# Masked attention, top-4 routed dense experts and a gated feed-forward layer

A Trainium2 kernel in raw Bass, and a series of changes to it. Each change is traced through the code, then its result is given.

The kernel runs attention, expert routing, dense experts and a gated feed-forward block, each in its own function with its own buffers and semaphores. Attention and the feed-forward block walk the tokens in units of 256 and 512 through two-deep buffers indexed by `b`, while every engine runs its own `step` program. Each shared buffer is guarded by a counting semaphore: a producer increments it on completion, and a consumer waits for a count computed from the unit number. In `norm_and_route` and `dense_experts` the vector engine forms a chain of 17 `link` instructions per pass, counted on `vc`, and the scalar and tensor engines wait for particular links. Most matrix operands are split into high and low parts, and three partial products are accumulated in PSUM.

## The inputs

The reference program's inputs, by name, type and shape:

~~~text
x: float32 [16, 256, 256]
ctx_1024: float32 [16, 256, 256]
mask_1x1xSxS2_if1: int32 [1, 1, 256, 256]
L0_xattn_Wq: float32 [256, 256]
L0_xattn_bq: float32 [256]
L0_xattn_Wk: float32 [256, 256]
L0_xattn_bk: float32 [256]
L0_xattn_Wv: float32 [256, 256]
L0_xattn_bv: float32 [256]
L0_xattn_Wo: float32 [256, 256]
L0_xattn_bo: float32 [256]
L0_ffn_router_w: float32 [256, 16]
L0_ffn_router_b: float32 [16]
L0_ffn_gate_up_proj: float32 [16, 256, 512]
L0_ffn_gate_up_bias: float32 [16, 512]
L0_ffn_down_proj: float32 [16, 256, 256]
L0_ffn_down_bias: float32 [16, 256]
L1_xattn_Wq: float32 [256, 256]
L1_xattn_bq: float32 [256]
L1_xattn_Wk: float32 [256, 256]
L1_xattn_bk: float32 [256]
L1_xattn_Wv: float32 [256, 256]
L1_xattn_bv: float32 [256]
L1_xattn_Wo: float32 [256, 256]
L1_xattn_bo: float32 [256]
L1_ffn_w_gate: int32 [768, 256]
L1_ffn_w_up: int32 [768, 256]
L1_ffn_w_down: int32 [256, 768]
~~~

## The kernel

This version passes the check below. Parts that the changes do not touch are left out, as marked.

~~~python
from contextlib import ExitStack
import numpy as np
import concourse.bass as bass
from concourse import mybir
ALU = mybir.AluOpType
ACT = mybir.ActivationFunctionType
F32 = mybir.dt.float32
F32R = mybir.dt.float32r
F16 = mybir.dt.float16
BF16 = mybir.dt.bfloat16
I32 = mybir.dt.int32
U32 = mybir.dt.uint32
AX_X = mybir.AxisListType.X
P = 128
D = 256
KC = D // P
TOKENS = 4096
H = 16
E = 16
DH = D // H
UNIT = 256
UNITS = TOKENS // UNIT
QT = UNIT // P
EPS = 1e-5
MSTEP = 32768.0
MASKED = 65280.0 * MSTEP
CREDIT = 16
def attention(nc, tag, x_in, x_out, ctx_t, w, mask_q, mask_k):
    with ExitStack() as ctx:
        def sb(name, shape, dt=F32):
            return ctx.enter_context(nc.sbuf_tensor(f"{tag}_{name}", shape, dt))
        def sem(name):
            return ctx.enter_context(nc.semaphore(f"{tag}_{name}"))
        ps_s = ctx.enter_context(nc.psum_tensor(f"{tag}_ps_s", [P, 2, QT, UNIT], F32))
        ps_t = ctx.enter_context(nc.psum_tensor(f"{tag}_ps_t", [P, 2, QT, UNIT], F32))
        ps_o = ctx.enter_context(nc.psum_tensor(f"{tag}_ps_o", [P, 2, 2, UNIT], F32))
        ps_a = ctx.enter_context(nc.psum_tensor(f"{tag}_ps_a", [P, 2, UNIT], F32))
        ps_b = ctx.enter_context(nc.psum_tensor(f"{tag}_ps_b", [P, 2, UNIT], F32))
# ... lines 39 to 79 left out
        const_ready = sem("const_ready")
        gp = sem("gp_setup")
        apart = sem("apart")
        with nc.Block() as block:
            @block.sync
            def _(sp):
                sp.dma_start(bq[:], w["bq"]).then_inc(const_loaded, 16)
                sp.dma_start(bk[:], w["bk"]).then_inc(const_loaded, 16)
                sp.dma_start(bv[:], w["bv"].partition_broadcast(P)).then_inc(const_loaded, 16)
                sp.dma_start(bo[:], w["bo"].partition_broadcast(P)).then_inc(const_loaded, 16)
                sp.dma_start(mraw[:, 0], mask_q).then_inc(const_loaded, 16)
                sp.dma_start(mraw[:, 1], mask_k).then_inc(const_loaded, 16)
                for n, name in enumerate(("wq", "wk", "wv", "wo")):
                    if n:
                        sp.wait_ge(w_used, n)
                    sp.dma_start(w_raw[:, 0:4 if name == "wo" else 2, :], w[name]).then_inc(w_loaded, 16)
            @block.gpsimd
            def _(pool):
                nc.gpsimd.memset(ident[:], 0.0).then_inc(gp, 1)
                nc.gpsimd.memset(ident16[:], 0.0).then_inc(gp, 1)
                nc.gpsimd.memset(v1[:], 1.0).then_inc(gp, 1)
                nc.gpsimd.memset(half[:], -0.5).then_inc(gp, 1)
                pool.wait_ge(gp, 4)
                for m in (ident, ident16):
                    nc.gpsimd.affine_select(out=m[:], in_=m[:], compare_op=ALU.not_equal, fill=1.0, base=0,
                                            pattern=[[-1, P]], channel_multiplier=1).then_inc(gp, 1)
            @block.vector
            def _(dve):
                for top in (32, 96):
                    nc.vector.memset(ks[top:top + 32], -MSTEP)
                done = 0
                for n, (name, dst) in enumerate((("wq", wq), ("wk", wk), ("wv", wv), ("wo", wo))):
                    c = 4 if name == "wo" else 2
                    dve.wait_ge(w_loaded, 16 * (n + 1))
                    if name == "wq":
                        nc.vector.tensor_scalar(w_raw[:, 0:c], w_raw[:, 0:c], DH ** -0.5, None, ALU.mult).then_inc(const_ready, 1)
                        done += 1
                        dve.wait_ge(const_ready, done)
                    nc.vector.tensor_copy(dst[:, 0], w_raw[:, 0:c]).then_inc(const_ready, 1)
                    done += 1
                    dve.wait_ge(const_ready, done)
                    nc.vector.tensor_tensor(dst[:, 1], w_raw[:, 0:c], dst[:, 0].bitcast(F32), ALU.subtract).then_inc(w_used, 1)
                dve.wait_ge(const_loaded, 96)
                nc.vector.tensor_scalar(bq[:], bq[:], DH ** -0.5, None, ALU.mult)
                nc.vector.tensor_scalar(mbias[:], mraw[:], 0.0, -MASKED, ALU.is_equal, ALU.mult)
# ... lines 125 to 136 left out
        ahi_done = sem("ahi_done"); alo_done = sem("alo_done"); wo_done = sem("wo_done"); y_done = sem("y_done")
        stored = [sem("stored0"), sem("stored1")]
        counters = {
            "act": [xhi_done, qh_done, kh_done, mh_done, exp_done, ahi_done],
# ... lines 141 to 145 left out
        def run_units(eng, step):
            step(-2, 0, False, False, True)
            step(-1, 1, False, True, True)
            with eng.Fori(0, UNITS // 2 - 1) as r:
                step(r * 2, 0, True, True, True)
                step(r * 2 + 1, 1, True, True, True)
            step(UNITS - 2, 0, True, True, False)
            step(UNITS - 1, 1, True, False, False)
        def start(eng, sems):
            for s in sems:
                eng.sem_inc(s, CREDIT)
        with nc.Block() as block:
            @block.sync
            def _(sp):
                def load(u, b):
                    sp.wait_ge(xn_done, c1 + 2 * (u - 1))
                    sp.wait_ge(xbo_done, c1 + u - 1)
                    for q, view in enumerate(x_in(u)):
                        sp.dma_start(xin[:, b, q], view).then_inc(x_loaded[b], 16)
                    sp.wait_ge(clo_done, c1 + u - 1)
                    sp.sem_inc(apart, 1)
                    sp.dma_start(cin[:, b], ctx_t(u)).then_inc(ctx_loaded[b], 16)
                def step(u, b, t, s, p):
                    if not s and not t:
                        load(0, 0)
                        load(1, 1)
                    if s:
                        for i, done in ((0, mh_done), (1, ml_done)):
                            sp.wait_ge(done, c1 + u + 2)
                            for par in range(2):
                                row = 64 * par + 48 + i
                                sp.dma_start(qs[row:row + 1, 1 - b], mt[8 * par:8 * par + 8, i, :]).then_inc(m_stacked, 16)
                    if p:
                        if t:
                            sp.wait_ge(st_done, c1 + 16 * u + 16)
                            sp.sem_inc(apart, 1)
                        for dst, stacked, hi, lo, hi_done, lo_done, order in (
                                (qs, qs_stacked, 0, 1, qh_done, ql_done, (0, 2, 1)),
                                (ks, ks_stacked, 2, 3, kh_done, kl_done, (0, 1, 2))):
                            parts = (hi, lo, hi) if dst is qs else (hi, hi, lo)
                            sp.wait_ge(hi_done, c1 + u + 3)
                            for n in order:
                                if parts[n] == lo:
                                    sp.wait_ge(lo_done, c1 + u + 3)
                                for par in range(2):
                                    row = 64 * par + 16 * n
                                    sp.dma_start(dst[row:row + 16, b].rearrange("d (j m) t -> d j (m t)", m=2),
                                                 nat[64 * par:64 * par + 64, parts[n]].rearrange("p m t -> p (m t)")
                                                 ).then_inc(stacked, 16)
                        if not isinstance(u, int) or u + 4 < UNITS:
                            load(u + 4, b)
                    if t:
                        sp.wait_ge(y_done, c1 + u + 1)
                        for q, view in enumerate(x_out(u)):
                            sp.dma_start(view, yout[:, b, q]).then_inc(stored[b], 16)
                for b in range(2):
                    sp.sem_inc(stored[b], 16)
                step(-2, 0, False, False, True)
                step(-1, 1, False, True, True)
                with sp.Fori(0, UNITS // 2 - 2) as r:
                    step(r * 2, 0, True, True, True)
                    step(r * 2 + 1, 1, True, True, True)
                step(UNITS - 4, 0, True, True, True)
                step(UNITS - 3, 1, True, True, True)
                step(UNITS - 2, 0, True, True, False)
                step(UNITS - 1, 1, True, False, False)
                for b in range(2):
                    sp.wait_ge(stored[b], 16 + 32 * (UNITS // 2))
            @block.gpsimd
            def _(pool):
                start(pool, counters["pool"])
                def step(u, b, t, s, p):
                    if not p:
                        return
                    n = u + 2
                    pool.wait_ge(mv_done, c1 + 2 * n + 2)
                    pool.wait_ge(xn_done, c1 + 2 * n)
                    pool.sem_inc(apart, 1)
                    nc.gpsimd.tensor_scalar(rstd[:], mv[:, :, 1], EPS, None, ALU.add).then_inc(rs1, 1)
                    pool.wait_ge(rs1, c1 + n + 1)
                    nc.gpsimd.tensor_tensor(rstd[:], rstd[:], half[:], ALU.pow).then_inc(rstd_done, 1)
                    pool.wait_ge(ctx_loaded[b], (n - b) * 8 + 16)
                    pool.wait_ge(v_done, c1 + n - 1)
                    pool.sem_inc(apart, 1)
                    nc.gpsimd.tensor_copy(chi[:, b], cin[:, b]).then_inc(chi_done, 1)
                    pool.wait_ge(chi_done, c1 + n + 1)
                    nc.gpsimd.tensor_tensor(clo[:, b], cin[:, b], chi[:, b].bitcast(F32), ALU.subtract).then_inc(clo_done, 1)
                    pool.wait_ge(x_loaded[b], (n - b) * 16 + 32)
                    pool.wait_ge(y_done, c1 + n - 1)
                    for q in range(QT):
                        last = nc.gpsimd.tensor_tensor(xbo[:, b, q], xin[:, b, q], bo[:], ALU.add)
                    last.then_inc(xbo_done, 1)
                run_units(pool, step)
            @block.scalar
            def _(act):
# ... lines 241 to 282 left out
            def _(dve):
                start(dve, counters["dve"])
                def step(u, b, t, s, p):
                    n = u + 2
                    def norm_a(g):
                        dve.wait_ge(pv_done, c1 + 16 * u + 8 * g + 8)
                        dve.wait_ge(recs_done, c1 + 2 * u + g)
                        nc.vector.reciprocal(rec[:], ps_o[:, g]).then_inc(rec_done, 1)
                    def norm_b(g):
                        dve.wait_ge(rec_done, c1 + 2 * u + g + 1)
                        dve.wait_ge(an_done, c1 + 2 * u + g)
                        dve.sem_inc(apart, 1)
                        nc.vector.stream_shuffle(recs[:], rec[:], [16 + i % 16 for i in range(32)]).then_inc(recs_done, 1)
                        dve.wait_ge(recs_done, c1 + 2 * u + g + 1)
                        dve.wait_ge(ahi_done, c1 + 2 * u + g)
                        dve.wait_ge(alo_done, c1 + 2 * u + g)
                        nc.vector.tensor_tensor(an[:], ps_o[:, g], recs[:], ALU.mult).then_inc(an_done, 1)
                    def part_low(g):
                        dve.wait_ge(ahi_done, c1 + 2 * u + g + 1)
                        nc.vector.tensor_tensor(alo[:, 2 * g:2 * g + 2], an[:], ahi[:, 2 * g:2 * g + 2].bitcast(F32),
                                                ALU.subtract).then_inc(alo_done, 1)
                    for h in range(H):
                        if s:
                            dve.wait_ge(s_done, c1 + 16 * (u + 1) + h + 1)
                            if h == 0:
                                dve.wait_ge(mtr_done, c1 + u + 1)
                            nc.vector.reduce_max(mx[:, :, 8 * (h % 2) + h // 2], ps_s[:, h % 2], AX_X).then_inc(max_done, 1)
                        if p and h == 1:
                            dve.wait_ge(x_loaded[b], (n - b) * 16 + 32)
                            for q in range(QT):
                                nc.vector.bn_stats(stats[:, q], xin[:, b, q]).then_inc(stats_done, 1)
                            for q in range(QT):
                                dve.wait_ge(stats_done, c1 + 2 * n + 1 + q)
                                dve.wait_ge(rstd_done, c1 + n)
                                dve.sem_inc(apart, 1)
                                nc.vector.bn_aggr(mv[:, q], stats[:, q]).then_inc(mv_done, 1)
                        if p and h == 4:
                            dve.wait_ge(rstd_done, c1 + n + 1)
                            dve.wait_ge(xt_done, c1 + n)
                            for q in range(QT):
                                nc.vector.tensor_scalar(xn[:, q], xin[:, b, q], mv[:, q, 0:1], rstd[:, q:q + 1],
                                                        ALU.subtract, ALU.mult).then_inc(xn_done, 1)
                        if p and h == 9:
                            dve.wait_ge(xhi_done, c1 + n + 1)
                            dve.wait_ge(q_done, c1 + n)
                            nc.vector.tensor_tensor(xlo[:], ps_a[:], xhi[:].bitcast(F32), ALU.subtract).then_inc(xlo_done, 1)
# ... lines 329 to 356 left out
                            dve.wait_ge(pv_done, c1 + 16 * u + 16)
                        for q in range(QT):
                            last = nc.vector.tensor_tensor(v1[:, b, q, :, 0:DH],
                                                           ps_a[:, q].rearrange("p (h d) -> p h d", d=DH),
                                                           bv[:].rearrange("p (h d) -> p h d", d=DH), ALU.add)
                        last.then_inc(v1_done, 1)
                    if t:
                        dve.wait_ge(wo_done, c1 + u + 1)
                        dve.wait_ge(xbo_done, c1 + u + 1)
                        if isinstance(u, int):
                            if u >= 2:
                                dve.wait_ge(stored[b], 16 + 32 * (u // 2))
                        else:
                            dve.wait_ge(stored[b], 16 + (u - b) * 16)
                        nc.vector.tensor_tensor(yout[:, b], ps_b[:], xbo[:, b], ALU.add).then_inc(y_done, 1)
                run_units(dve, step)
            @block.tensor
            def _(pe):
                start(pe, counters["pe"])
                def three(out, pairs):
                    ops = [(x, y) for ah, al, bh, bl in pairs for x, y in ((ah, bh), (ah, bl), (al, bh))]
                    for i, (x, y) in enumerate(ops):
                        last = nc.tensor.matmul(out, x, y, start=i == 0, stop=i == len(ops) - 1)
                    return last
                def step(u, b, t, s, p):
# ... lines 382 to 461 left out
def norm_and_route(nc, x_in, w, xt_hi, xt_lo, xres, scores):
    with ExitStack() as ctx:
        def sb(name, shape, dt=F32):
            return ctx.enter_context(nc.sbuf_tensor(f"rt_{name}", shape, dt))
        def sem(name):
            return ctx.enter_context(nc.semaphore(f"rt_{name}"))
        T = TOKENS // P
        ps_x = ctx.enter_context(nc.psum_tensor("rt_ps_x", [P, 2, 512], F32))
        ps_l = ctx.enter_context(nc.psum_tensor("rt_ps_l", [P, 2, 512], F32))
# ... lines 471 to 480 left out
        part = sb("part", [P, 4, E])
        loaded = sem("loaded"); gp = sem("gp"); apart = sem("apart"); vc = sem("vc"); rs = sem("rs"); xt_done = sem("xt_done")
        hi_done = sem("hi_done"); xtc = sem("xtc"); lg_done = sem("lg_done"); e_done = sem("e_done"); ran = sem("ran")
        mvd = sem("mvd")
        with nc.Block() as block:
            @block.sync
            def _(sp):
                sp.dma_start(rw[:], w["router_w"].rearrange("(c p) n -> p c n", p=P)).then_inc(loaded, 16)
                sp.dma_start(rb[:], w["router_b"].partition_broadcast(P)).then_inc(loaded, 16)
                sp.dma_start(xres[:], x_in.rearrange("(t p) d -> p t d", p=P)).then_inc(loaded, 16)
            @block.gpsimd
            def _(pool):
                nc.gpsimd.memset(ident[:], 0.0).then_inc(gp, 1)
                nc.gpsimd.memset(half[:], -0.5).then_inc(gp, 1)
                nc.gpsimd.iota(iota[:], [[1, E]], base=0, channel_multiplier=0, allow_small_or_imprecise_dtypes=True).then_inc(gp, 1)
                pool.wait_ge(gp, 3)
                nc.gpsimd.affine_select(out=ident[:], in_=ident[:], compare_op=ALU.not_equal, fill=1.0, base=0,
                                        pattern=[[-1, P]], channel_multiplier=1).then_inc(gp, 1)
                with pool.Fori(0, T) as i:
                    pool.wait_ge(mvd, i + 1)
                    pool.sem_inc(apart, 1)
                    nc.gpsimd.tensor_scalar(rstd[:], mv[:, 1:2], EPS, None, ALU.add).then_inc(rs, 1)
                    pool.wait_ge(rs, i * 2 + 1)
                    nc.gpsimd.tensor_tensor(rstd[:], rstd[:], half[:], ALU.pow).then_inc(rs, 1)
            NV = 17
            @block.vector
            def _(dve):
                dve.wait_ge(loaded, 48)
                dve.wait_ge(gp, 4)
                with dve.Fori(0, T) as i:
                    cnt = [0]
                    def link(ins):
                        cnt[0] += 1
                        ins.then_inc(vc, 1)
                        dve.wait_ge(vc, i * NV + cnt[0])
                    link(nc.vector.bn_stats(stats[:], xres[:, i, :]))
                    dve.sem_inc(apart, 1)
                    nc.vector.bn_aggr(mv[:], stats[:]).then_inc(mvd, 1)
                    dve.wait_ge(rs, i * 2 + 2)
                    link(nc.vector.tensor_scalar(xn[:], xres[:, i, :], mv[:, 0:1], rstd[:], ALU.subtract, ALU.mult))
                    dve.wait_ge(xt_done, i + 1)
                    link(nc.vector.tensor_copy(xt[:], ps_x[:, 0, 0:256].rearrange("p (c t) -> p c t", c=KC)))
                    dve.wait_ge(hi_done, i + 1)
                    link(nc.vector.tensor_tensor(xt_lo[:, :, bass.ds(i * P, P)], xt[:], xt_hi[:, :, bass.ds(i * P, P)], ALU.subtract))
                    dve.wait_ge(lg_done, i + 1)
                    link(nc.vector.tensor_tensor(logits[:], ps_l[:, 0, 0:E], rb[:], ALU.add))
                    dve.sem_inc(apart, 1)
                    link(nc.vector.max(best[:], logits[:]))
                    dve.sem_inc(apart, 1)
                    link(nc.vector.max_index(which[:], best[:], logits[:]))
                    link(nc.vector.tensor_copy(whichf[:], which[:]))
                    link(nc.vector.tensor_scalar(neg[:], best[:, 0:1], -1.0, None, ALU.mult))
                    dve.wait_ge(e_done, i + 1)
                    link(nc.vector.reciprocal(rtot[:], total[:]))
                    link(nc.vector.tensor_scalar(wexp[:], wexp[:], rtot[:], None, ALU.mult))
                    for k in range(4):
                        link(nc.vector.tensor_scalar(part[:, k], iota[:], whichf[:, k:k + 1], wexp[:, k:k + 1], ALU.is_equal, ALU.mult))
                    link(nc.vector.tensor_tensor(part[:, 0:2], part[:, 0:2], part[:, 2:4], ALU.add))
                    link(nc.vector.tensor_tensor(scores[:, i, :], part[:, 0], part[:, 1], ALU.add))
                    assert cnt[0] == NV, cnt
            @block.scalar
            def _(act):
                with act.Fori(0, T) as i:
                    act.wait_ge(vc, i * NV + 3)
                    nc.scalar.copy(xt_hi[:, :, bass.ds(i * P, P)], xt[:]).then_inc(hi_done, 1)
                    act.wait_ge(vc, i * NV + 9)
                    nc.scalar.activation(wexp[:], best[:, 0:4], ACT.Exp, bias=neg[:], accum_out=total[:]).then_inc(e_done, 1)
            @block.tensor
            def _(pe):
                pe.wait_ge(loaded, 48)
                pe.wait_ge(gp, 4)
                with pe.Fori(0, T) as i:
                    pe.wait_ge(vc, i * NV + 2)
                    for c in range(KC):
                        last = nc.tensor.transpose(ps_x[:, 0, c * P:c * P + P], xn[:, c * P:c * P + P], ident[:])
                    last.then_inc(xt_done, 1)
                    pe.wait_ge(vc, i * NV + 3)
                    for c in range(KC):
                        last = nc.tensor.matmul(ps_l[:, 0, 0:E], xt[:, c], rw[:, c], start=c == 0, stop=c == KC - 1)
                    last.then_inc(lg_done, 1)
                    pe.wait_ge(vc, i * NV + 5)
def dense_experts(nc, x_out, w, xt_hi, xt_lo, xres, scores):
    I2 = 256
    G = 8
    WS = 64.0
    with ExitStack() as ctx:
        def sb(name, shape, dt=F32):
            return ctx.enter_context(nc.sbuf_tensor(f"de_{name}", shape, dt))
        def sem(name):
            return ctx.enter_context(nc.semaphore(f"de_{name}"))
        ps_g = ctx.enter_context(nc.psum_tensor("de_ps_g", [P, 4, 512], F32))
        ps_y = ctx.enter_context(nc.psum_tensor("de_ps_y", [P, 4, 512], F32))
# ... lines 573 to 576 left out
        gb = sb("gb", [P, 4]); db = sb("db", [P, 256])
        g1 = sb("g1", [P, 2, 512]); u1 = sb("u1", [P, 2, 512]); sg = sb("sg", [P, 2, 512])
        ahi = sb("ahi", [P, 2, 512], F16); alo = sb("alo", [P, 2, 512], F16)
        yt = sb("yt", [P, 4, 256])
        apart = sem("apart"); wl = sem("wl"); wr = sem("wr"); vc = sem("vc"); gd = sem("gd"); ac = sem("ac"); yd = sem("yd"); st = sem("st")
        NV = 17
        NW = 4
        with nc.Block() as block:
            @block.sync
            def _(sp):
                with sp.Fori(0, E) as e:
                    sp.wait_ge(vc, 1 + e * G * NV)
                    sp.sem_inc(apart, 1)
                    sp.dma_start(wraw[:, 0:4].rearrange("p (c n) m -> p c (n m)", c=2), w["gate_up"][bass.ds(e * 256, 256), :].rearrange("(c p) n -> p c n", p=P)).then_inc(wl, 16)
                    sp.dma_start(draw[:], w["down"][bass.ds(e * 256, 256), :].rearrange("(c p) n -> p c n", p=P)).then_inc(wl, 16)
                    sp.dma_start(gb[:], w["gu_bias"][:, bass.ds(e * 4, 4)]).then_inc(wl, 16)
                    sp.dma_start(db[:], w["d_bias"][bass.ds(e, 1), :].partition_broadcast(P)).then_inc(wl, 16)
                sp.wait_ge(vc, 1 + E * G * NV)
                sp.dma_start(x_out.rearrange("(t p) d -> p t d", p=P), xres[:]).then_inc(st, 16)
                sp.wait_ge(st, 16)
            @block.vector
            def _(dve):
                dve.sem_inc(vc, 1)
                with dve.Fori(0, E) as e:
                    dve.wait_ge(wl, e * 64 + 64)
                    nc.vector.tensor_scalar(wraw[:, 0:4], wraw[:, 0:4], WS, None, ALU.mult).then_inc(wr, 1)
                    dve.wait_ge(wr, e * 6 + 1)
                    nc.vector.tensor_copy(whi[:].rearrange("p c n -> p (c n)"), wraw[:, 0:4].rearrange("p c n -> p (c n)")).then_inc(wr, 1)
                    dve.wait_ge(wr, e * 6 + 2)
                    nc.vector.tensor_tensor(wlo[:].rearrange("p c n -> p (c n)"), wraw[:, 0:4].rearrange("p c n -> p (c n)"), whi[:].rearrange("p c n -> p (c n)"), ALU.subtract).then_inc(wr, 1)
                    nc.vector.tensor_scalar(draw[:], draw[:], WS, None, ALU.mult).then_inc(wr, 1)
                    dve.wait_ge(wr, e * 6 + 4)
                    nc.vector.tensor_copy(dhi[:], draw[:]).then_inc(wr, 1)
                    dve.wait_ge(wr, e * 6 + 5)
                    nc.vector.tensor_tensor(dlo[:], draw[:], dhi[:], ALU.subtract).then_inc(wr, 1)
                    with dve.Fori(0, G) as g:
                        it = e * G + g
                        cnt = [0]
                        def link(ins):
                            cnt[0] += 1
                            ins.then_inc(vc, 1)
                            dve.wait_ge(vc, 1 + it * NV + cnt[0])
                        dve.wait_ge(gd, it + 1)
                        for m in range(2):
                            link(nc.vector.tensor_scalar(g1[:, m], ps_g[:, m], 1.0 / WS, gb[:, m:m + 1], ALU.mult, ALU.add))
                            link(nc.vector.tensor_scalar(u1[:, m], ps_g[:, 2 + m], 1.0 / WS, gb[:, 2 + m:3 + m], ALU.mult, ALU.add))
                        link(nc.vector.tensor_scalar(g1[:], g1[:], 7.0, None, ALU.min))
                        link(nc.vector.tensor_scalar(u1[:], u1[:], -7.0, 7.0, ALU.max, ALU.min))
                        link(nc.vector.scalar_tensor_tensor(u1[:], u1[:], 1.0, g1[:], ALU.add, ALU.mult))
                        dve.wait_ge(ac, it * 2 + 1)
                        link(nc.vector.tensor_tensor(u1[:], u1[:], sg[:], ALU.mult))
                        dve.wait_ge(ac, it * 2 + 2)
                        link(nc.vector.tensor_tensor(alo[:], u1[:], ahi[:], ALU.subtract))
                        dve.wait_ge(yd, it + 1)
                        for t in range(4):
                            link(nc.vector.scalar_tensor_tensor(yt[:, t], ps_y[:, t, 0:256], 1.0 / WS, db[:], ALU.mult, ALU.add))
                        for t in range(4):
                            tile = g * 4 + t
                            link(nc.vector.scalar_tensor_tensor(xres[:, tile, :], yt[:, t], scores[:, tile, bass.ds(e, 1)], xres[:, tile, :], ALU.mult, ALU.add))
                        assert cnt[0] == NV, cnt
            @block.scalar
            def _(act):
                with act.Fori(0, E * G) as it:
                    act.wait_ge(vc, 1 + it * NV + 5)
                    nc.scalar.activation(sg[:], g1[:], ACT.Sigmoid, scale=1.702).then_inc(ac, 1)
                    act.wait_ge(vc, 1 + it * NV + 8)
                    nc.scalar.copy(ahi[:], u1[:]).then_inc(ac, 1)
            @block.tensor
            def _(pe):
                with pe.Fori(0, E) as e:
                    pe.wait_ge(wr, e * 6 + 6)
                    pe.sem_inc(apart, 1)
                    with pe.Fori(0, G) as g:
                        it = e * G + g
                        pe.wait_ge(vc, 1 + it * NV)
                        for m in range(4):
                            ops = [(a, b, c) for c in range(2) for a, b in ((whi, xt_hi), (whi, xt_lo), (wlo, xt_hi))]
                            for n, (a, b, c) in enumerate(ops):
                                last = nc.tensor.matmul(ps_g[:, m], a[:, c, m * P:m * P + P], b[:, c, bass.ds(g * 512, 512)], start=n == 0, stop=n == 5)
                        last.then_inc(gd, 1)
                        pe.wait_ge(vc, 1 + it * NV + 9)
                        for t in range(4):
                            ops = [(a, b, c) for c in range(2) for a, b in ((ahi, dhi), (ahi, dlo), (alo, dhi))]
                            for n, (a, b, c) in enumerate(ops):
                                last = nc.tensor.matmul(ps_y[:, t, 0:256], a[:, c, t * P:t * P + P], b[:, c], start=n == 0, stop=n == 5)
                        last.then_inc(yd, 1)
def gated_ffn(nc, x_in, x_out, w):
    U = 512
    UN = TOKENS // U
    QT = U // P
    HC = 768 // P
    S = float(np.float32(1.0 / 127.0))
    with ExitStack() as ctx:
        def sb(name, shape, dt=F32):
            return ctx.enter_context(nc.sbuf_tensor(f"ff_{name}", shape, dt))
        def sem(name):
            return ctx.enter_context(nc.semaphore(f"ff_{name}"))
        ps_x = ctx.enter_context(nc.psum_tensor("ff_ps_x", [P, KC, U], F32))
        ps_g = ctx.enter_context(nc.psum_tensor("ff_ps_g", [P, 2, 2, U], F32))
        ps_y = ctx.enter_context(nc.psum_tensor("ff_ps_y", [P, 2, U], F32))
# ... lines 677 to 689 left out
        yout = sb("yout", [P, 2, QT, D])
        w_loaded = sem("w_loaded"); w_split = sem("w_split"); gp = sem("gp"); apart = sem("apart")
        with nc.Block() as block:
            @block.sync
            def _(sp):
                n = 0
                for c in range(KC):
                    for name in ("wg", "wu"):
                        if n:
                            sp.wait_ge(w_split, 3 * n)
                        sp.dma_start(wint[:], w[name][c * P:c * P + P, :]).then_inc(w_loaded, 16)
                        n += 1
                for g in range(2):
                    sp.wait_ge(w_split, 3 * n)
                    sp.dma_start(wint[:].rearrange("p (c n) -> p c n", n=D), w["wd"][g * 384:g * 384 + 384, :].rearrange("(c p) n -> p c n", p=P)).then_inc(w_loaded, 16)
                    n += 1
            @block.gpsimd
            def _(pool):
                nc.gpsimd.memset(ident[:], 0.0).then_inc(gp, 1)
                nc.gpsimd.memset(half[:], -0.5).then_inc(gp, 1)
                pool.wait_ge(gp, 2)
                nc.gpsimd.affine_select(out=ident[:], in_=ident[:], compare_op=ALU.not_equal, fill=1.0, base=0,
                                        pattern=[[-1, P]], channel_multiplier=1).then_inc(gp, 1)
            @block.vector
            def _(dve):
                parts = [(t[:, 0, c], t[:, 1, c]) for c in range(KC) for t in (wg, wu)]
                parts += [(wd[:, 0, 3 * g:3 * g + 3].rearrange("p c n -> p (c n)"),
                           wd[:, 1, 3 * g:3 * g + 3].rearrange("p c n -> p (c n)")) for g in range(2)]
                for n, (hi, lo) in enumerate(parts):
                    dve.wait_ge(w_loaded, 16 * n + 16)
                    nc.vector.tensor_copy(wf[:], wint[:]).then_inc(w_split, 1)
                    dve.wait_ge(w_split, 3 * n + 1)
                    nc.vector.tensor_copy(hi, wf[:]).then_inc(w_split, 1)
                    dve.wait_ge(w_split, 3 * n + 2)
                    nc.vector.tensor_tensor(lo, wf[:], hi.bitcast(F32), ALU.subtract).then_inc(w_split, 1)
                    dve.wait_ge(w_split, 3 * n + 3)
# ... lines 726 to 731 left out
        hlo_done = sem("hlo_done"); y_done = sem("y_done"); out_done = sem("out_done")
        stored = [sem("stored0"), sem("stored1")]
        counters = {
            "act": [xhi_done, sg_done, hhi_done],
# ... lines 736 to 739 left out
        def start(eng, sems):
            for s in sems:
                eng.sem_inc(s, CREDIT)
        def run_units(eng, step):
            step(-1, 1, True, False, False)
            step(0, 0, True, True, False)
            with eng.Fori(0, UN // 2 - 1) as r:
                step(r * 2 + 1, 1, True, True, True)
                step(r * 2 + 2, 0, True, True, True)
            step(UN - 1, 1, False, True, True)
            step(UN, 0, False, False, True)
        with nc.Block() as block:
            @block.sync
            def _(sp):
                def step(u, b, more, here, d):
                    if more:
                        sp.wait_ge(xn_done, c1 + 4 * (u + 1))
                        sp.dma_start(xin[:, b], x_in(u + 2)).then_inc(x_loaded[b], 16)
                    if here:
                        sp.wait_ge(out_done, c1 + 4 * (u - 1))
                        sp.dma_start(xres[:, b], x_in(u)).then_inc(res_loaded[b], 16)
                    if d:
                        sp.wait_ge(out_done, c1 + 4 * u)
                        sp.dma_start(x_out(u - 1), yout[:, 1 - b]).then_inc(stored[1 - b], 16)
                for b in range(2):
                    sp.sem_inc(stored[b], 16)
                step(-2, 0, True, False, False)
                step(-1, 1, True, False, False)
                step(0, 0, True, True, False)
                with sp.Fori(0, UN // 2 - 2) as r:
                    step(r * 2 + 1, 1, True, True, True)
                    step(r * 2 + 2, 0, True, True, True)
                step(UN - 3, 1, True, True, True)
                step(UN - 2, 0, False, True, True)
                step(UN - 1, 1, False, True, True)
                step(UN, 0, False, False, True)
                for b in range(2):
                    sp.wait_ge(stored[b], 16 + 16 * (UN // 2))
            @block.gpsimd
            def _(pool):
                start(pool, counters["pool"])
                def step(u, b, n, g, d):
                    def low(j):
                        pool.wait_ge(hhi_done, c1 + 6 * u + j + 1)
                        nc.gpsimd.tensor_tensor(hlo[:, b, j], hf[:, j % 2], hhi[:, b, j].bitcast(F32), ALU.subtract).then_inc(hlo_done, 1)
                    for j in range(HC):
                        if g:
                            low(j)
                        if n and j == 0:
                            pool.wait_ge(mv_done, c1 + 4 * (u + 1) + 4)
                            pool.wait_ge(xn_done, c1 + 4 * (u + 1))
                            pool.sem_inc(apart, 1)
                            nc.gpsimd.tensor_scalar(rstd[:], mv[:, :, 1], EPS, None, ALU.add).then_inc(rs1, 1)
                            pool.wait_ge(rs1, c1 + u + 2)
                            nc.gpsimd.tensor_tensor(rstd[:], rstd[:], half[:], ALU.pow).then_inc(rstd_done, 1)
                run_units(pool, step)
            @block.scalar
            def _(act):
                start(act, counters["act"])
                def step(u, b, n, g, d):
                    def silu(j):
                        act.wait_ge(gu_done, c1 + 6 * u + j + 1)
                        act.wait_ge(hf_done, c1 + 6 * u + j - 1)
                        nc.scalar.activation(sg[:, j % 2], ps_g[:, j % 2, 0], ACT.Silu, scale=S).then_inc(sg_done, 1)
                    def high(j):
                        act.wait_ge(hf_done, c1 + 6 * u + j + 1)
                        if j == 0:
                            act.wait_ge(y_done, c1 + 4 * (u - 1))
                        nc.scalar.copy(hhi[:, b, j], hf[:, j % 2]).then_inc(hhi_done, 1)
                    if g:
                        for j in range(HC):
                            silu(j)
                            if j:
                                high(j - 1)
                    if n:
                        act.wait_ge(xt_done, c1 + u + 2)
                        for c in range(KC):
                            last = nc.scalar.copy(xhi[:, c], ps_x[:, c])
                        last.then_inc(xhi_done, 1)
                    if g:
                        high(HC - 1)
                run_units(act, step)
            @block.vector
            def _(dve):
                start(dve, counters["dve"])
                def step(u, b, n, g, d):
                    m = u + 1
                    for j in range(HC):
# ... lines 828 to 831 left out
                        if n and j == 0:
# ... lines 833 to 835 left out
                            for q in range(QT):
                                dve.wait_ge(stats_done, c1 + 4 * m + 1 + q)
                                dve.sem_inc(apart, 1)
                                nc.vector.bn_aggr(mv[:, q], stats[:, q]).then_inc(mv_done, 1)
                        if n and j == 2:
                            dve.wait_ge(rstd_done, c1 + m + 1)
                            dve.wait_ge(xt_done, c1 + m)
                            for q in range(QT):
                                nc.vector.tensor_scalar(xn[:, q], xin[:, 1 - b, q], mv[:, q, 0:1], rstd[:, q:q + 1],
                                                        ALU.subtract, ALU.mult).then_inc(xn_done, 1)
                        if d and j >= 2:
                            t = j - 2
                            dve.wait_ge(y_done, c1 + 4 * (u - 1) + t + 1)
                            if t == 0:
                                dve.wait_ge(res_loaded[1 - b], (u - 1 - (1 - b)) * 8 + 16)
                                if isinstance(u, int):
                                    if (u - 1) // 2 > 0:
                                        dve.wait_ge(stored[1 - b], 16 + 16 * ((u - 1) // 2))
                                else:
                                    dve.wait_ge(stored[1 - b], 16 + (u - 1 - (1 - b)) * 8)
                            nc.vector.scalar_tensor_tensor(yout[:, 1 - b, t], ps_y[:, t % 2, 0:D], S * S, xres[:, 1 - b, t],
                                                           ALU.mult, ALU.add).then_inc(out_done, 1)
                    if n:
                        dve.wait_ge(xhi_done, c1 + m + 1)
                        for c in range(KC):
                            last = nc.vector.tensor_tensor(xlo[:, c], ps_x[:, c], xhi[:, c].bitcast(F32), ALU.subtract)
                        last.then_inc(xlo_done, 1)
                run_units(dve, step)
            @block.tensor
            def _(pe):
                start(pe, counters["pe"])
# ... lines 867 to 896 left out
def build(nc, ins, out, only=None):
    x = ins["x"]
    scratch = lambda name: nc.dram_tensor(name, [TOKENS, D], F32, kind="Internal").ap()
# ... lines 900 to 902 left out
    def natural(a):
        return lambda u: [a[bass.ds(u * UNIT + q * P, P), :] for q in range(2)]
    def wide(a):
        return lambda u: a[bass.ds(u * 512, 512), :].rearrange("(q p) d -> p q d", p=P)
# ... lines 907 to 914 left out
    def tiles(a):
        return a.rearrange("(q p) k -> p q k", p=P)
# ... lines 917 to 920 left out
    if only in (None, "MOE"):
        with nc.sbuf_tensor("xt_hi", [P, KC, TOKENS], F16) as xt_hi, nc.sbuf_tensor("xt_lo", [P, KC, TOKENS], F16) as xt_lo, \
                nc.sbuf_tensor("xres", [P, TOKENS // P, D], F32) as xres, nc.sbuf_tensor("scores", [P, TOKENS // P, E], F32) as scores:
# ... lines 924 to 929 left out
_ORDER = np.array([(4 * jj + 2 * m + par) * DH + d for m in range(2) for par in range(2) for d in range(DH) for jj in range(4)])
# ... lines 931 to 960 left out
def kernel(**inputs):
# ... lines 962 to 965 left out
    ins = {k[3:]: nc.dram_tensor(k, v.shape, mybir.dt.from_np(v.dtype), kind="ExternalInput").ap() for k, v in arrays.items()}
    out = nc.dram_tensor("out", [TOKENS, D], F32, kind="ExternalOutput").ap()
# ... lines 968 to 971 left out
~~~

## The check

Each version is built for the chip and then run in the instruction-level simulator with its race detector on. The run must end, and the outputs must be finite and agree with the reference within bounds. A version can fail by a data race (a PSUM bank conflict among them), a semaphore race, a deadlock, NaN or inf, wrong values, a read of memory that it has not written, or a refusal by the build. The simulator fills memory that was never written with NaN and refuses most reads of bytes that still belong to an earlier tile.

## Change 1, to the kernel above

~~~diff
--- before.py
+++ after.py
@@ -648,13 +648,13 @@
                     pe.sem_inc(apart, 1)
                     with pe.Fori(0, G) as g:
                         it = e * G + g
-                        pe.wait_ge(vc, 1 + it * NV)
+                        pe.wait_ge(vc, it * NV)
                         for m in range(4):
                             ops = [(a, b, c) for c in range(2) for a, b in ((whi, xt_hi), (whi, xt_lo), (wlo, xt_hi))]
                             for n, (a, b, c) in enumerate(ops):
                                 last = nc.tensor.matmul(ps_g[:, m], a[:, c, m * P:m * P + P], b[:, c, bass.ds(g * 512, 512)], start=n == 0, stop=n == 5)
                         last.then_inc(gd, 1)
-                        pe.wait_ge(vc, 1 + it * NV + 9)
+                        pe.wait_ge(vc, it * NV + 9)
                         for t in range(4):
                             ops = [(a, b, c) for c in range(2) for a, b in ((ahi, dhi), (ahi, dlo), (alo, dhi))]
                             for n, (a, b, c) in enumerate(ops):
~~~

In `dense_experts`, the tensor engine's two waits on `vc` change from `1 + it * NV` and `1 + it * NV + 9` to `it * NV` and `it * NV + 9`, with the other uses of `vc` as they were. Two things are to be checked: whether the matmuls into `ps_g` start only after its previous contents are read, and whether the matmuls into `ps_y` start only after `ahi` and `alo` are written.

`dve.sem_inc(vc, 1)` puts `vc` at 1, and each `link` adds 1, so link k of pass `it` brings it to 1 + 17·it + k. Links 1 to 4 read `ps_g`. The wait `it * NV` equals 1 + 17·(it − 1) + 16, so it passes after link 16 of the previous pass, twelve links after the last read. At pass 0 there are no previous contents. The matmuls into `ps_g` are held long enough.

`ahi` is written by `nc.scalar.copy(ahi[:], u1[:])` behind `act.wait_ge(vc, 1 + it * NV + 8)`. `alo` is link 9, which follows that copy through `ac`. The tensor engine's `it * NV + 9` is the same number as `1 + it * NV + 8`, so link 8 releases both engines at once.

In pass 0 `vc` reaches 9 at link 8. The scalar engine only then starts a copy of 1,024 elements per partition, while the first matmul into `ps_y` already reads `ahi`. `ahi` is unwritten, and its bytes still count as an earlier tensor's. `alo` is exposed too, but the list `ops` reads `ahi` first.

Verdict: it reads memory that it has not written, or goes out of bounds.

Result: the version read memory that it had not written, or went out of bounds.

~~~text
RuntimeError: Attempt to read data for sbuf tensor de_ahi (id: 78) accessed memory that's potentially conflicting with
  - l0_pt (line 31, 
~~~

## Change 2, to the kernel above

~~~diff
--- before.py
+++ after.py
@@ -198,8 +198,6 @@
                         sp.wait_ge(y_done, c1 + u + 1)
                         for q, view in enumerate(x_out(u)):
                             sp.dma_start(view, yout[:, b, q]).then_inc(stored[b], 16)
-                for b in range(2):
-                    sp.sem_inc(stored[b], 16)
                 step(-2, 0, False, False, True)
                 step(-1, 1, False, True, True)
                 with sp.Fori(0, UNITS // 2 - 2) as r:
@@ -210,7 +208,7 @@
                 step(UNITS - 2, 0, True, True, False)
                 step(UNITS - 1, 1, True, False, False)
                 for b in range(2):
-                    sp.wait_ge(stored[b], 16 + 32 * (UNITS // 2))
+                    sp.wait_ge(stored[b], 32 * (UNITS // 2))
             @block.gpsimd
             def _(pool):
                 start(pool, counters["pool"])
@@ -365,9 +363,9 @@
                         dve.wait_ge(xbo_done, c1 + u + 1)
                         if isinstance(u, int):
                             if u >= 2:
-                                dve.wait_ge(stored[b], 16 + 32 * (u // 2))
+                                dve.wait_ge(stored[b], 32 * (u // 2))
                         else:
-                            dve.wait_ge(stored[b], 16 + (u - b) * 16)
+                            dve.wait_ge(stored[b], (u - b) * 16)
                         nc.vector.tensor_tensor(yout[:, b], ps_b[:], xbo[:, b], ALU.add).then_inc(y_done, 1)
                 run_units(dve, step)
             @block.tensor
@@ -585,18 +583,17 @@
             @block.sync
             def _(sp):
                 with sp.Fori(0, E) as e:
-                    sp.wait_ge(vc, 1 + e * G * NV)
+                    sp.wait_ge(vc, e * G * NV)
                     sp.sem_inc(apart, 1)
                     sp.dma_start(wraw[:, 0:4].rearrange("p (c n) m -> p c (n m)", c=2), w["gate_up"][bass.ds(e * 256, 256), :].rearrange("(c p) n -> p c n", p=P)).then_inc(wl, 16)
                     sp.dma_start(draw[:], w["down"][bass.ds(e * 256, 256), :].rearrange("(c p) n -> p c n", p=P)).then_inc(wl, 16)
                     sp.dma_start(gb[:], w["gu_bias"][:, bass.ds(e * 4, 4)]).then_inc(wl, 16)
                     sp.dma_start(db[:], w["d_bias"][bass.ds(e, 1), :].partition_broadcast(P)).then_inc(wl, 16)
-                sp.wait_ge(vc, 1 + E * G * NV)
+                sp.wait_ge(vc, E * G * NV)
                 sp.dma_start(x_out.rearrange("(t p) d -> p t d", p=P), xres[:]).then_inc(st, 16)
                 sp.wait_ge(st, 16)
             @block.vector
             def _(dve):
-                dve.sem_inc(vc, 1)
                 with dve.Fori(0, E) as e:
                     dve.wait_ge(wl, e * 64 + 64)
                     nc.vector.tensor_scalar(wraw[:, 0:4], wraw[:, 0:4], WS, None, ALU.mult).then_inc(wr, 1)
@@ -615,7 +612,7 @@
                         def link(ins):
                             cnt[0] += 1
                             ins.then_inc(vc, 1)
-                            dve.wait_ge(vc, 1 + it * NV + cnt[0])
+                            dve.wait_ge(vc, it * NV + cnt[0])
                         dve.wait_ge(gd, it + 1)
                         for m in range(2):
                             link(nc.vector.tensor_scalar(g1[:, m], ps_g[:, m], 1.0 / WS, gb[:, m:m + 1], ALU.mult, ALU.add))
@@ -637,9 +634,9 @@
             @block.scalar
             def _(act):
                 with act.Fori(0, E * G) as it:
-                    act.wait_ge(vc, 1 + it * NV + 5)
+                    act.wait_ge(vc, it * NV + 5)
                     nc.scalar.activation(sg[:], g1[:], ACT.Sigmoid, scale=1.702).then_inc(ac, 1)
-                    act.wait_ge(vc, 1 + it * NV + 8)
+                    act.wait_ge(vc, it * NV + 8)
                     nc.scalar.copy(ahi[:], u1[:]).then_inc(ac, 1)
             @block.tensor
             def _(pe):
@@ -648,13 +645,13 @@
                     pe.sem_inc(apart, 1)
                     with pe.Fori(0, G) as g:
                         it = e * G + g
-                        pe.wait_ge(vc, 1 + it * NV)
+                        pe.wait_ge(vc, it * NV)
                         for m in range(4):
                             ops = [(a, b, c) for c in range(2) for a, b in ((whi, xt_hi), (whi, xt_lo), (wlo, xt_hi))]
                             for n, (a, b, c) in enumerate(ops):
                                 last = nc.tensor.matmul(ps_g[:, m], a[:, c, m * P:m * P + P], b[:, c, bass.ds(g * 512, 512)], start=n == 0, stop=n == 5)
                         last.then_inc(gd, 1)
-                        pe.wait_ge(vc, 1 + it * NV + 9)
+                        pe.wait_ge(vc, it * NV + 9)
                         for t in range(4):
                             ops = [(a, b, c) for c in range(2) for a, b in ((ahi, dhi), (ahi, dlo), (alo, dhi))]
                             for n, (a, b, c) in enumerate(ops):
@@ -761,8 +758,6 @@
                     if d:
                         sp.wait_ge(out_done, c1 + 4 * u)
                         sp.dma_start(x_out(u - 1), yout[:, 1 - b]).then_inc(stored[1 - b], 16)
-                for b in range(2):
-                    sp.sem_inc(stored[b], 16)
                 step(-2, 0, True, False, False)
                 step(-1, 1, True, False, False)
                 step(0, 0, True, True, False)
@@ -774,7 +769,7 @@
                 step(UN - 1, 1, False, True, True)
                 step(UN, 0, False, False, True)
                 for b in range(2):
-                    sp.wait_ge(stored[b], 16 + 16 * (UN // 2))
+                    sp.wait_ge(stored[b], 16 * (UN // 2))
             @block.gpsimd
             def _(pool):
                 start(pool, counters["pool"])
@@ -850,9 +845,9 @@
                                 dve.wait_ge(res_loaded[1 - b], (u - 1 - (1 - b)) * 8 + 16)
                                 if isinstance(u, int):
                                     if (u - 1) // 2 > 0:
-                                        dve.wait_ge(stored[1 - b], 16 + 16 * ((u - 1) // 2))
+                                        dve.wait_ge(stored[1 - b], 16 * ((u - 1) // 2))
                                 else:
-                                    dve.wait_ge(stored[1 - b], 16 + (u - 1 - (1 - b)) * 8)
+                                    dve.wait_ge(stored[1 - b], (u - 1 - (1 - b)) * 8)
                             nc.vector.scalar_tensor_tensor(yout[:, 1 - b, t], ps_y[:, t % 2, 0:D], S * S, xres[:, 1 - b, t],
                                                            ALU.mult, ALU.add).then_inc(out_done, 1)
                     if n:
~~~

The change removes the starting increments of `stored` in `attention` and `gated_ffn` and of `vc` in `dense_experts`, and takes the same amounts off the waits on them. Two things are to be checked: whether every wait on `vc` names the same link as before, including the first pass at zero, and whether every wait on `stored` still covers the stores that read `yout`.

With `dve.sem_inc(vc, 1)` gone, `vc` starts at 0 and link k of pass `it` brings it to 17·it + k. The waits name `it * NV + cnt[0]`, `+ 5` (the clamp of `g1`), `+ 8` (the product with `sg`), `+ 9` (`alo`), `it * NV`, and on the sync engine 136·e and 2,176. Counts and waits both fell by 1, so each wait names its old link. At zero the waits pass at once, when no earlier pass exists to protect; `wr` still holds the first matmuls.

In `attention` each unit stores two views for 32 counts. Before unit u overwrites `yout[:, b]`, u // 2 earlier units used that buffer, and both `32 * (u // 2)` and `(u - b) * 16` ask for all of them. The final 256 is eight units.

In `gated_ffn` a unit counts 16; in the loop `(u - 1 - (1 - b)) * 8` is 16·r, covering r earlier stores, and the final 64 is four units. The next store from a guarded buffer is issued only behind `y_done` or `out_done`, so no later increment can replace an earlier one.

Verdict: it passes the check.

Result: the version passed the check.

## Change 3, on top of change 2

~~~diff
--- before.py
+++ after.py
@@ -198,6 +198,8 @@
                         sp.wait_ge(y_done, c1 + u + 1)
                         for q, view in enumerate(x_out(u)):
                             sp.dma_start(view, yout[:, b, q]).then_inc(stored[b], 16)
+                for b in range(2):
+                    sp.sem_inc(stored[b], 16)
                 step(-2, 0, False, False, True)
                 step(-1, 1, False, True, True)
                 with sp.Fori(0, UNITS // 2 - 2) as r:
~~~

In `attention`, the sync engine again adds 16 to each `stored[b]` before its first step, while the waits on `stored` keep their values. Two things are to be checked: whether the vector engine's wait on `stored[b]` covers both earlier stores out of `yout[:, b]` before overwriting it, and whether the sync engine's final wait covers the last stores to `x_out`.

The sync engine adds 16 to each `stored[b]` before its first step, and each unit then adds 16 for each of two stores from `yout[:, b, q]`. The vector engine asks for `32 * (u // 2)` before overwriting the buffer. Take unit 15, b = 1: seven earlier units, 1 to 13, issued 14 stores, and 16 + 14·16 is 240. The wait asks for 32·7 = 224, which 13 stores reach.

The two stores of unit 13 are issued back to back and share the semaphore. The Trainium skill's page "DMA: Bandwidth & Descriptors" states that a DMA's engines finish independently and that two DMAs in flight on one semaphore can fill each other's count. The wait can pass with one of them still reading `yout[:, 1]`, and the `tensor_tensor` then overwrites bytes that are being stored.

The sync engine's final wait has the same shortfall: it asks for 256 where the count ends at 272, so one last store is uncovered. It is met later, because unit 15's stores wait for `y_done`, which follows the vector engine's wait. The vector engine's wait is ambiguous, and `x_out` can receive another unit's rows.

Verdict: it fails with a semaphore race.

Result: the version failed with a semaphore race.

~~~text
SemaphoreRace: DVE (I-1462) waits for semaphore $148 l0_stored1 >= 224, which can be met by SP (I-401) (incremented it to 224) and also by SP (I-402) (incremented it to 240): on hardware the wait may pass after either.
~~~
